# A change to a kernel

A Trainium2 kernel in Tile for eight cores. Each change is traced through the code before it is run; then its result is given, and at the end why.

## The inputs

From the reference program:

~~~python
kernel_name = 'mk_xattn_ffn_d1_seqx_r4_1a51a3'
~~~

The reference program's inputs, by name, type and shape, before any split over the cores:

~~~text
x: bfloat16 [4, 512, 512]
ctx_2048: bfloat16 [4, 512, 512]
L0_xattn_Wh: bfloat16 [4, 128, 128]
L0_xattn_wg_w: bfloat16 [512, 512]
L0_xattn_wo_w: bfloat16 [512, 512]
L0_xattn_gn_gamma: bfloat16 [512]
L0_xattn_gn_beta: bfloat16 [512]
L0_ffn_Wg: bfloat16 [16, 512]
L0_ffn_W1: bfloat16 [16, 352, 512]
L0_ffn_W3: bfloat16 [16, 352, 512]
L0_ffn_W2: bfloat16 [16, 512, 352]
L0_ffn_Ws1: bfloat16 [704, 512]
L0_ffn_Ws3: bfloat16 [704, 512]
L0_ffn_Ws2: bfloat16 [512, 704]
~~~

## The kernel

This version passes the check below.

~~~python
import numpy as np
import ml_dtypes
from contextlib import ExitStack
import concourse.bass as bass
from concourse import mybir
from concourse.masks import make_identity
BF = mybir.dt.bfloat16
F32 = mybir.dt.float32
I32 = mybir.dt.int32
ALU = mybir.AluOpType
ACT = mybir.ActivationFunctionType
AX = mybir.AxisListType
PE = mybir.EngineType.PE
GROUPS = [list(range(8))]
H, HD, S, D, NB = 4, 128, 512, 512, 4
CAP = 64
LN_EPS = 1e-5
GN_EPS = 1e-3
CH = (0, 128, 224)
SCH = (0, 128, 256, 384, 512, 576)
def input_shard_spec():
    e = ("core_a", "core_b", "hbm")
    return {
        "x": (None, e, None),
    }
def decay_table():
    gam = 1.0 - 2.0 ** (-5.0 - np.arange(H, dtype=np.float64))
    idx = np.arange(S, dtype=np.float64)
    expo = idx[None, :] - idx[:, None]
    dm = np.where(expo[None] <= 0, gam[:, None, None] ** np.minimum(expo, 0)[None], 0.0)
    dm = dm / np.sqrt(dm.sum(-1))[:, None, :] / np.sqrt(HD)
    t = dm.reshape(H, 8, 32, 2, 4, 128).transpose(1, 5, 0, 4, 3, 2)
    t = np.ascontiguousarray(t).reshape(8, 128, H * 4 * 64)
    odd = np.broadcast_to((np.arange(8) % 2)[:, None, None], (8, 128, 2)) ^ np.array([0, 1])
    return np.concatenate([t, odd], axis=2).astype(ml_dtypes.bfloat16)
def kernel(tc, ins, outs):
    with ExitStack() as es:
        es.enter_context(tc.manual_schedule(engines={PE}))
        body(tc, ins, outs[0], es)
def body(tc, ins, out, es):
    nc = tc.nc
    V, A, G, T, SP = nc.vector, nc.scalar, nc.gpsimd, nc.tensor, nc.sync
    mtab = nc.inline_tensor(decay_table(), name="decay_table")
    cp = es.enter_context(tc.sbuf_pool(name="const", bufs=1))
    bg = es.enter_context(tc.sbuf_pool(name="big", bufs=2))
    wk = es.enter_context(tc.sbuf_pool(name="work", bufs=2))
    pp = es.enter_context(tc.psum_pool(name="psum", bufs=7))
    pw = es.enter_context(tc.psum_pool(name="psumw", bufs=1))
    def ps(shape, dt=F32):
        return pp.tile(shape, dt, name="ps", tag="ps")
    A.preload_act_table_set("natural_log_exp_and_others")
    epst = cp.tile([128, 2], F32, name="epst")
    V.memset(epst[:, 0:1], LN_EPS)
    V.memset(epst[:, 1:2], GN_EPS)
    wz = cp.tile([128, 512], BF, name="wz")
    V.memset(wz[:], 0.0)
    wps = pw.tile([128, 512], F32, name="wps")
    def warm(n, cols=512):
        for _ in range(n):
            T.matmul(wps[:, 0:cols], lhsT=wz[:, 0:128], rhs=wz[:, 0:cols], start=True, stop=True)
    x_sb = cp.tile([128, 2, D], BF, name="x_sb")
    SP.dma_start(out=x_sb[:], in_=ins["x"][:].rearrange("b (s a) d -> (b s) a d", a=2))
    whT = cp.tile([128, H * HD], BF, name="whT")
    SP.dma_start_transpose(out=whT[:], in_=ins["L0_xattn_Wh"][:].rearrange("h d e -> (h d) e"))
    ctx = bg.tile([128, NB, 4, D], BF, name="ctx", tag="big")
    for b in range(NB):
        SP.dma_start(out=ctx[:, b], in_=ins["ctx_2048"][b].rearrange("(j p) d -> p j d", p=128))
    pid = SP.partition_id()
    wg = cp.tile([128, 4, D], BF, name="wg")
    SP.dma_start(out=wg[:], in_=ins["L0_xattn_wg_w"][:].rearrange("(k p) n -> p k n", p=128))
    mtp = cp.tile([128, H * 4 * 64 + 2], BF, name="mtp")
    SP.dma_start(out=mtp[:], in_=mtab[bass.ds(pid, 1)].rearrange("a p f -> (a p) f"))
    mt = mtp[:, 0:H * 256].rearrange("p (h j s) -> p h j s", h=H, j=4)
    gb = cp.tile([8, 128], BF, name="gb")
    SP.dma_start(out=gb[0:4, :], in_=ins["L0_xattn_gn_gamma"][:].rearrange("(k p) -> k p", p=128))
    SP.dma_start(out=gb[4:8, :], in_=ins["L0_xattn_gn_beta"][:].rearrange("(k p) -> k p", p=128))
    wh = cp.tile([128, H, HD], BF, name="wh")
    SP.dma_start(out=wh[:], in_=ins["L0_xattn_Wh"][:].rearrange("h d e -> d h e"))
    wo = cp.tile([128, 4, D], BF, name="wo")
    SP.dma_start(out=wo[:], in_=ins["L0_xattn_wo_w"][:].rearrange("(k p) n -> p k n", p=128))
    wgT = cp.tile([128, 4, 16], BF, name="wgT")
    SP.dma_start_transpose(out=wgT[:], in_=ins["L0_ffn_Wg"][:])
    ws1T = cp.tile([128, 4, 704], BF, name="ws1T")
    ws3T = cp.tile([128, 4, 704], BF, name="ws3T")
    ws2T = cp.tile([128, 6, D], BF, name="ws2T")
    SP.dma_start_transpose(out=ws1T[:], in_=ins["L0_ffn_Ws1"][:])
    SP.dma_start_transpose(out=ws3T[:], in_=ins["L0_ffn_Ws3"][:])
    SP.dma_start_transpose(out=ws2T[:, 0:5], in_=ins["L0_ffn_Ws2"][:, 0:640])
    SP.dma_start_transpose(out=ws2T[:, 5], in_=ins["L0_ffn_Ws2"][:, 576:704])
    w1T = cp.tile([128, 4, 704], BF, name="w1T")
    w3T = cp.tile([128, 4, 704], BF, name="w3T")
    w2T = cp.tile([128, 3, 2 * D], BF, name="w2T")
    for w, n in ((w1T, "L0_ffn_W1"), (w3T, "L0_ffn_W3")):
        SP.dma_start_transpose(out=w[:], in_=ins[n][bass.ds(pid * 2, 2)].rearrange("e i d -> (e i) d"))
    w2f = ins["L0_ffn_W2"][bass.ds(pid * 2, 2)].rearrange("e d i -> (e d) i")
    SP.dma_start_transpose(out=w2T[:, 0:2], in_=w2f[:, 0:256])
    SP.dma_start_transpose(out=w2T[:, 2], in_=w2f[:, 224:352])
    ident = cp.tile([128, 128], BF, name="ident")
    make_identity(nc, ident[:])
    tri = cp.tile([128, 128], BF, name="tri")
    G.memset(tri[:], 1.0)
    G.affine_select(out=tri[:], in_=tri[:], compare_op=ALU.is_gt, fill=0.0, base=0,
                    pattern=[[1, 128]], channel_multiplier=-1)
    G.affine_select(out=tri[:], in_=tri[:], compare_op=ALU.not_equal, fill=-128.0, base=0,
                    pattern=[[1, 128]], channel_multiplier=-1)
    avg = cp.tile([128, 128], BF, name="avg")
    G.memset(avg[:], 1.0 / D)
    slot = cp.tile([128, CAP, 16], BF, name="slot")
    G.iota(slot[:], pattern=[[1, CAP], [0, 16]], base=-128, channel_multiplier=0, allow_small_or_imprecise_dtypes=True)
    gm8 = cp.tile([128, 2, 8], F32, name="gm8")
    V.memset(gm8[:], -1.0)
    def rstd_of(dst, var, eps):
        A.activation(dst, var, ACT.Ln, bias=epst[:, eps:eps + 1])
        A.activation(dst, dst, ACT.Exp, scale=-0.5)
    def moments(src):
        st = wk.tile([128, 6], F32, name="st")
        V.bn_stats(st[:], src)
        mv = wk.tile([128, 2], F32, name="mv")
        V.bn_aggr(mv[:], st[:])
        rs = wk.tile([128, 1], F32, name="rs")
        rstd_of(rs[:], mv[:, 1:2], 0)
        return mv, rs
    def transpose_tokens(dst, src):
        p = ps([128, 4, 2, 128], BF)
        for bp in range(2):
            for k in range(4):
                T.transpose(p[:, k, bp, :], src[:, bp, k * 128:(k + 1) * 128], ident[:])
        V.tensor_copy(dst, p[:].rearrange("p k b t -> p k (b t)"))
    warm(9)
    pg = ps([128, H, 128])
    for h in range(H):
        T.matmul(pg[:, h], lhsT=whT[:, h * 128:(h + 1) * 128], rhs=whT[:, h * 128:(h + 1) * 128],
                 start=True, stop=True)
    gm = cp.tile([128, H, 128], BF, name="gm")
    A.copy(gm[:], pg[:])
    xn = cp.tile([128, 2, D], BF, name="xn")
    for a in range(2):
        mv, rs = moments(x_sb[:, a])
        V.tensor_scalar(xn[:, a], x_sb[:, a], mv[:, 0:1], rs[:], ALU.subtract, ALU.mult)
    warm(2)
    xnT = cp.tile([128, 4, 256], BF, name="xnT")
    transpose_tokens(xnT[:], xn)
    ctxT = bg.tile([128, NB, H, S], BF, name="ctxT", tag="big")
    def flip_ctx(b):
        for hh in range(2):
            p = ps([128, 2, 4, 128], BF)
            for h in range(2):
                for j in range(4):
                    c0 = (2 * hh + h) * 128
                    T.transpose(p[:, h, j], ctx[:, b, j, c0:c0 + 128], ident[:])
            dst = ctxT[:, b, 2 * hh:2 * hh + 2].rearrange("p h t -> p (h t)")
            src = p[:].rearrange("p h j t -> p (h j t)")
            if hh == 0 or b == 3:
                V.tensor_copy(dst, src)
            else:
                A.copy(dst, src)
    flip_ctx(0)
    qT = cp.tile([128, H, 256], BF, name="qT")
    for hh in range(2):
        p = ps([128, 2, 256])
        for h in range(2):
            T.matmul(p[:, h], lhsT=gm[:, 2 * hh + h], rhs=xnT[:, 2 * hh + h], start=True, stop=True)
        A.copy(qT[:, 2 * hh:2 * hh + 2], p[:])
    for b in range(1, NB):
        flip_ctx(b)
    pgb = ps([128, 8], BF)
    wT = cp.tile([128, 4, 256], BF, name="wT")
    at = cp.tile([128, H, 4, 64], BF, name="at")
    uT = cp.tile([128, H, 256], BF, name="uT")
    def scores(h):
        p = ps([128, 4, 64])
        for j in range(4):
            for b in range(NB):
                T.matmul(p[:, j], lhsT=ctxT[:, b, h, j * 128:(j + 1) * 128],
                         rhs=qT[:, h].rearrange("p (a t) -> p a t", a=2)[:, :, b * 32:(b + 1) * 32],
                         start=b == 0, stop=b == 3)
        tm = wk.tile([128, 4, 64], BF, name="tm")
        A.activation(tm[:], p[:], ACT.Abs)
        tb = wk.tile([128, 4, 64], BF, name="tb")
        V.tensor_tensor(tb[:], tm[:], mt[:, h], ALU.mult)
        V.tensor_scalar(at[:, h], tb[:], 1.0, None, ALU.max)
    def mix(h):
        p = ps([128, 2, 128])
        for b in range(NB):
            for j in range(4):
                T.matmul(p[:, :, b * 32:(b + 1) * 32], lhsT=ctx[:, b, j, h * 128:(h + 1) * 128], rhs=at[:, h, j],
                         start=j == 0, stop=j == 3)
        A.copy(uT[:, h], p[:].rearrange("p a t -> p (a t)"))
    gbT = cp.tile([128, 8], F32, name="gbT")
    wG = cp.tile([128, 4, 256], BF, name="wG")
    wB = cp.tile([128, 4, 256], BF, name="wB")
    wsum = cp.tile([128, H], F32, name="wsum")
    wbar = cp.tile([128, H, 128], BF, name="wbar")
    wc = cp.tile([128, H, 128], BF, name="wc")
    po = [ps([128, 2, 256]) for _ in range(2)]
    def project(h):
        for g in range(H):
            T.matmul(po[g // 2][:, g % 2], lhsT=wc[:, h] if g == h else wbar[:, h], rhs=uT[:, h],
                     start=h == 0 and g % 2 == 0, stop=h == 3 and g % 2 == 1, skip_group_check=True)
    px = [ps([128, D]) for _ in range(2)]
    def gate():
        for kk in range(2):
            p = ps([128, 2, 256])
            for k2 in range(2):
                for k in range(4):
                    c0 = (2 * kk + k2) * 128
                    T.matmul(p[:, k2], lhsT=wg[:, k, c0:c0 + 128], rhs=xnT[:, k], start=k == 0, stop=k == 3)
            A.activation(wT[:, 2 * kk:2 * kk + 2], p[:], ACT.Relu)
    def shift(a):
        for k in range(4):
            T.matmul(px[a][:], lhsT=wB[:, k, a * 128:(a + 1) * 128], rhs=wo[:, k], start=False, stop=False)
    scores(0)
    scores(1)
    T.transpose(pgb[:], gb[:], ident[0:8, 0:8])
    V.tensor_copy(gbT[:], pgb[:])
    V.tensor_reduce(wsum[:], wh[:], AX.X, ALU.add)
    G.tensor_scalar(wbar[:], wsum[:].unsqueeze(2).broadcast_to([128, H, 128]), -1.0 / D, None, ALU.mult)
    G.tensor_tensor(wc[:], wbar[:], wh[:], ALU.add)
    scores(2)
    scores(3)
    mix(0)
    mix(1)
    gate()
    project(0)
    mix(2)
    project(1)
    mix(3)
    project(2)
    for k in range(4):
        V.tensor_scalar(wG[:, k], wT[:, k], gbT[:, k:k + 1], None, ALU.mult)
        V.tensor_scalar(wB[:, k], wT[:, k], gbT[:, 4 + k:5 + k], None, ALU.mult)
    for a in range(2):
        T.matmul(px[a][:], lhsT=ident[:], rhs=x_sb[:, a], start=True, stop=False)
    project(3)
    pv = ps([128, 256])
    t1 = cp.tile([128, 4, 256], BF, name="t1")
    shift(0)
    for g in range(2):
        sq = wk.tile([128, 2, 256], BF, name="sq")
        A.activation(sq[:], po[g][:], ACT.Square)
        for h in range(2):
            T.matmul(pv[:], lhsT=avg[:], rhs=sq[:, h], start=g + h == 0, stop=g + h == 2)
        V.tensor_tensor(t1[:, 2 * g:2 * g + 2], po[g][:], wG[:, 2 * g:2 * g + 2], ALU.mult)
    rv = cp.tile([128, 256], F32, name="rv")
    A.activation(rv[:], pv[:], ACT.Ln, bias=epst[:, 1:2])
    rb = cp.tile([128, 256], BF, name="rb")
    A.activation(rb[:], rv[:], ACT.Exp, scale=-0.5)
    zT = cp.tile([128, 4, 256], BF, name="zT")
    shift(1)
    for g in range(2):
        V.tensor_tensor(zT[:, 2 * g:2 * g + 2], t1[:, 2 * g:2 * g + 2],
                        rb[:].unsqueeze(1).broadcast_to([128, 2, 256]), ALU.mult)
    for a in range(2):
        for k in range(4):
            T.matmul(px[a][:], lhsT=zT[:, k, a * 128:(a + 1) * 128], rhs=wo[:, k], start=False, stop=k == 3)
    oddf = cp.tile([128, 2], F32, name="oddf")
    G.tensor_copy(oddf[:], mtp[:, H * 256:H * 256 + 2])
    wgP = cp.tile([128, 4, 8, 2], BF, name="wgP")
    wgt = cp.tile([128, 4, 8, 2], BF, name="wgt")
    wg4 = wgT[:].rearrange("p k (s e) -> p k s e", e=2)
    G.tensor_scalar(wgt[:], wg4, oddf[:, 1:2], None, ALU.mult)
    for e in range(2):
        G.tensor_scalar(wgP[:, :, :, e], wg4[:, :, :, 1 - e], oddf[:, 0:1], None, ALU.mult)
    G.tensor_tensor(wgP[:], wgP[:], wgt[:], ALU.add)
    G.memset(ws2T[0:64, 5], 0.0)
    G.memset(w2T[0:32, 2], 0.0)
    xn2 = cp.tile([128, 2, D], BF, name="xn2")
    x1 = cp.tile([128, 2, D], F32, name="x1")
    warm(3)
    xn2T = cp.tile([128, 4, 256], BF, name="xn2T")
    cw = cp.tile([128, 2, 16], BF, name="cw")
    f = cp.tile([128, 2, 16], BF, name="f")
    hold = []
    def normalise(a):
        mv, rs = moments(px[a][:])
        if a == 0:
            V.tensor_scalar(xn2[:, 0], px[0][:], mv[:, 0:1], rs[:], ALU.subtract, ALU.mult)
        else:
            nb = wk.tile([128, 1], F32, name="nb")
            V.scalar_tensor_tensor(nb[:], mv[:, 0:1], -1.0, rs[:], ALU.mult, ALU.mult)
            A.activation(xn2[:, 1], px[1][:], ACT.Identity, bias=nb[:], scale=rs[:])
    def logits(a):
        p = ps([128, 4, 128], BF)
        for k in range(4):
            T.transpose(p[:, k], xn2[:, a, k * 128:(k + 1) * 128], ident[:])
        V.tensor_copy(xn2T[:, :, a * 128:(a + 1) * 128], p[:])
        warm(2)
        pl = ps([128, 16])
        for k in range(4):
            T.matmul(pl[:], lhsT=xn2T[:, k, a * 128:(a + 1) * 128], rhs=wgP[:, k].rearrange("p s e -> p (s e)"),
                     start=k == 0, stop=k == 3)
        return pl
    def route(a, pl):
        rt = lambda n, w: wk.tile([128, w], F32, name=n)
        mx = rt("mx", 1)
        V.tensor_reduce(mx[:], pl[:], AX.X, ALU.max, negate=True)
        ex = rt("ex", 16)
        A.activation(ex[:], pl[:], ACT.Exp, bias=mx[:])
        V.tensor_reduce(gm8[:, a, 0:4], ex[:].rearrange("p (g e) -> p g e", g=4), AX.X, ALU.max)
        g8 = rt("g8", 8)
        V.max(g8[:], gm8[:, a])
        mk = rt("mk", 16)
        V.scalar_tensor_tensor(mk[:].rearrange("p (g e) -> p g e", g=4),
                               gm8[:, a, 0:4].unsqueeze(2).broadcast_to([128, 4, 4]), g8[:, 1:2],
                               ex[:].rearrange("p (g e) -> p g e", g=4), ALU.is_ge, ALU.mult)
        m8 = rt("m8", 8)
        V.max(m8[:], mk[:])
        V.tensor_scalar(f[:, a], mk[:], m8[:, 3:4], None, ALU.is_ge)
        return ex, mk
    def weights(a, ex, mk):
        rt = lambda n, w: wk.tile([128, w], F32, name=n)
        sm = rt("sm", 1)
        V.tensor_reduce(sm[:], ex[:], AX.X, ALU.add)
        rc = rt("rc", 1)
        V.reciprocal(rc[:], sm[:])
        V.scalar_tensor_tensor(cw[:, a], mk[:], rc[:], f[:, a], ALU.mult, ALU.mult)
    hs = cp.tile([128, 6, 256], BF, name="hs")
    acc = cp.tile([128, 2, D], F32, name="acc")
    def shared_up(c):
        p = ps([128, 2, 256])
        for i, w in enumerate((ws1T, ws3T)):
            for k in range(4):
                T.matmul(p[:, i], lhsT=w[:, k, SCH[c]:SCH[c] + 128], rhs=xn2T[:, k], start=k == 0, stop=k == 3)
        sl = wk.tile([128, 256], BF, name="sl")
        A.activation(sl[:], p[:, 0], ACT.Silu)
        V.tensor_tensor(hs[:, c], sl[:], p[:, 1], ALU.mult)
    def shared_down(a):
        p = ps([128, D])
        for c in range(6):
            T.matmul(p[:], lhsT=hs[:, c, a * 128:(a + 1) * 128], rhs=ws2T[:, c], start=c == 0, stop=c == 5)
        V.tensor_tensor(acc[:, a], p[:], x1[:, a], ALU.add)
    rk = cp.tile([128, 2, 16], BF, name="rk")
    sel = [cp.tile([128, CAP, 16], BF, name=f"sel{i}") for i in range(2)]
    xs = [cp.tile([128, 8, 4, 128], BF, name=f"xs{i}") for i in range(2)]
    xr = [cp.tile([128, 8, 4, 128], BF, name=f"xr{i}") for i in range(2)]
    def select(a):
        pr = ps([128, 16])
        T.matmul(pr[:], lhsT=tri[:], rhs=f[:, a], start=True, stop=True)
        V.tensor_copy(rk[:, a], pr[:])
        V.tensor_tensor(sel[a][:], slot[:], rk[:, a].unsqueeze(1).broadcast_to([128, CAP, 16]), ALU.is_equal)
    def by_slot(t):
        return t[:].rearrange("p c (s e) -> p s e c", e=2)
    def pack(a):
        for k in range(4):
            for g in range(2):
                p = ps([128, 4, 128])
                T.matmul(p[:].rearrange("p s (e c) -> p s e c", e=2), lhsT=xn2[:, a, k * 128:(k + 1) * 128],
                         rhs=by_slot(sel[a])[:, 4 * g:4 * g + 4], start=True, stop=True)
                if g == 0 or k == 3:
                    A.copy(xs[a][:, 4 * g:4 * g + 4, k], p[:])
                else:
                    V.tensor_copy(xs[a][:, 4:8, k], p[:])
        with tc.collective(replica_groups=GROUPS, shared_outs=[xr[a][:]], sems=1, stream=f"xr{a}") as cc:
            (recv,) = cc.sems
            inc = cc.remote_dma_broadcast_einops(
                xr[a][:].rearrange("p r k c -> p r (k c)"), xs[a][:].rearrange("p s k c -> p s (k c)"),
                remote_sem=recv, rearrange="R p S f -> S p R f")
            cc.wait_inc(recv, inc, acquire=[xr[a][:]])
    ret = [cp.tile([128, 8, 128], BF, name=f"ret{i}") for i in range(2)]
    def weigh(a):
        sw = wk.tile([128, CAP, 16], BF, name="sw")
        V.tensor_tensor(sw[:], sel[a][:], cw[:, a].unsqueeze(1).broadcast_to([128, CAP, 16]), ALU.mult)
        sw2 = wk.tile([128, 8, 2, CAP], BF, name="sw2")
        G.tensor_copy(sw2[:], by_slot(sw))
        return sw2
    def weigh_flip(a, sw2):
        p = ps([128, 8, 128], BF)
        for r in range(8):
            T.transpose(p[:, r], sw2[:, r].rearrange("p e c -> p (e c)"), ident[:])
        V.tensor_copy(ret[a][:], p[:])
    def picked(a, e, k):
        base = xr[a][:, 0, k]
        lead = tuple(base.ap[0])
        if e == 0:
            return bass.AP(base.tensor, base.offset, [lead, (1024, 4), (512 + CAP, 2), (1, CAP)])
        return bass.AP(base.tensor, base.offset + 512, [lead, (1024, 4), (CAP - 512, 2), (1, CAP)])
    def up(a, e):
        hT = wk.tile([128, 3, 512], BF, name="hT", bufs=3)
        for c in range(3):
            pa = []
            for w in (w1T, w3T):
                p = ps([128, 512])
                for k in range(4):
                    c0 = e * 352 + CH[c]
                    T.matmul(p[:].rearrange("p (j q c) -> p j q c", q=2, c=CAP), lhsT=w[:, k, c0:c0 + 128],
                             rhs=picked(a, e, k), start=k == 0, stop=k == 3)
                pa.append(p)
            sl = wk.tile([128, 512], BF, name="sle")
            A.activation(sl[:], pa[0][:], ACT.Silu)
            V.tensor_tensor(hT[:, c], sl[:], pa[1][:], ALU.mult)
        return hT
    ys = [cp.tile([128, 1, 8, D], BF, name="ys0"), cp.tile([128, 2, 8, D // 2], BF, name="ys1")]
    def down(a, e, hT, cb=0):
        n = ys[a].shape[3]
        for j in range(4):
            p = ps([128, n])
            for c in range(3):
                T.matmul(p[:], lhsT=hT[:, c, j * 128:(j + 1) * 128],
                         rhs=w2T[:, c, e * D + cb * n:e * D + (cb + 1) * n], start=c == 0, stop=c == 2)
            A.copy(ys[a][0:64, cb, 2 * j + e], p[0:64])
            V.tensor_copy(ys[a][64:128, cb, 2 * j + 1 - e], p[64:128])
    rcv = bg.tile([128, 2, 8 * D], BF, name="rcv", tag="big")
    fa = bg.tile([128, 2, 8 * D], BF, name="fa", tag="big")
    fin = [cp.tile([128, D], BF, name=f"fin{i}") for i in range(2)]
    def block(t, a, cb):
        n = ys[a].shape[3]
        return t[:, a, cb * 8 * n:(cb + 1) * 8 * n].rearrange("p (r f) -> p r f", r=8)
    def to_owner(a, cb=0):
        dst = block(rcv, a, cb)
        with tc.collective(replica_groups=GROUPS, shared_outs=[dst], sems=1, stream=f"rcv{a}{cb}") as cc:
            (recv,) = cc.sems
            inc = cc.remote_dma_broadcast_einops(dst, ys[a][:, cb], remote_sem=recv, rearrange="R p S f -> S p R f")
            cc.wait_inc(recv, inc, acquire=[dst])
    def finish(a, cb=0):
        n = ys[a].shape[3]
        src, dst, cols = block(rcv, a, cb), block(fa, a, cb), slice(cb * n, (cb + 1) * n)
        p = ps([128, n])
        for r in range(8):
            T.matmul(p[:], lhsT=ret[a][:, r], rhs=src[:, r], start=r == 0, stop=r == 7)
        V.tensor_tensor(fin[a][:, cols], p[:], acc[:, a, cols], ALU.add)
        with tc.collective(replica_groups=GROUPS, shared_outs=[dst], sems=1, stream=f"fa{a}{cb}") as cc:
            (recv,) = cc.sems
            inc = cc.remote_dma_broadcast_einops(dst, fin[a][:, cols], remote_sem=recv, repeat="R p f -> S p R f")
            cc.wait_inc(recv, inc, acquire=[dst])
    def store(a, cb=0):
        n = ys[a].shape[3]
        src = block(fa, a, cb)
        return [(SP if b % 2 == 0 else A).dma_start(
            out=out[b].rearrange("(r s a) d -> a s r d", a=2, s=32)[a][:, :, cb * n:(cb + 1) * n],
            in_=src[b * 32:(b + 1) * 32]) for b in range(NB)]
    normalise(0)
    normalise(1)
    pls = [logits(0), logits(1)]
    rs = [route(a, pls[a]) for a in range(2)]
    for a in range(2):
        A.copy(x1[:, a], px[a][:])
    shared_up(0)
    select(0)
    shared_up(1)
    select(1)
    pack(0)
    pack(1)
    for a in range(2):
        weights(a, *rs[a])
    for c in range(2, 6):
        shared_up(c)
    sw = [weigh(a) for a in range(2)]
    h0 = up(0, 0)
    weigh_flip(0, sw[0])
    h1 = up(0, 1)
    down(0, 0, h0)
    down(0, 1, h1)
    to_owner(0)
    weigh_flip(1, sw[1])
    h0 = up(1, 0)
    shared_down(0)
    h1 = up(1, 1)
    finish(0)
    down(1, 0, h0, 0)
    down(1, 1, h1, 0)
    to_owner(1, 0)
    down(1, 0, h0, 1)
    down(1, 1, h1, 1)
    to_owner(1, 1)
    shared_down(1)
    warm(4)
    finish(1, 0)
    finish(1, 1)
    store(0)
    store(1, 0)
    store(1, 1)
~~~

## The check

Each version is built for the chip and then run in the instruction-level simulator with its race detector on. The run must end, and the outputs must be finite and agree with the reference within bounds. A version can fail by a data race, a semaphore race, a deadlock, NaN or inf, wrong values, a read of memory that it has not written, or a refusal by the build. The simulator fills memory that was never written with NaN and refuses most reads of bytes that still belong to an earlier tile. Tile gives a tile its slot at its first write; tiles of one tag take their slots in the order in which the code first writes them, while other ready work may be reordered; a deadlock over slots is found when the kernel is built. The race detector takes semaphore waits and drains, with what follows from them, as order. Queue order serves between TensorE's matmuls and transposes, except in the row-tile case below; on another engine it does not order a compute instruction's write after an earlier compute instruction's read, whatever the distance. It also counts as data races, when nothing orders them, two engines on one PSUM bank and 32-partition quadrant, reads included; two matmuls from different row tiles of one tiling mode into one bank and quadrant; and two Pool instructions in which different Q7 cores both read or both write the same 16 partitions, the cores being counted from each operand's start partition. A wait on an engine's compute instruction covers its earlier compute instructions. Most reads of SBUF or PSUM bytes last written under another tensor's name are refused, padding included.

## Change 1, to the kernel above

~~~diff
--- before.py
+++ after.py
@@ -44,6 +44,7 @@
     cp = es.enter_context(tc.sbuf_pool(name="const", bufs=1))
     bg = es.enter_context(tc.sbuf_pool(name="big", bufs=2))
     wk = es.enter_context(tc.sbuf_pool(name="work", bufs=2))
+    fb = es.enter_context(tc.sbuf_pool(name="spill", bufs=1))
     pp = es.enter_context(tc.psum_pool(name="psum", bufs=7))
     pw = es.enter_context(tc.psum_pool(name="psumw", bufs=1))
     def ps(shape, dt=F32):
@@ -329,6 +330,66 @@
         for c in range(6):
             T.matmul(p[:], lhsT=hs[:, c, a * 128:(a + 1) * 128], rhs=ws2T[:, c], start=c == 0, stop=c == 5)
         V.tensor_tensor(acc[:, a], p[:], x1[:, a], ALU.add)
+    over = cp.tile([128, 1], I32, name="over")
+    def count_over():
+        p = ps([128, 2, 16])
+        T.matmul(p[:], lhsT=avg[:], rhs=f[:], start=True, stop=True)
+        top = wk.tile([128, 1], F32, name="top")
+        V.tensor_reduce(top[:], p[:], AX.XY, ALU.max)
+        V.tensor_scalar(over[:], top[:], (CAP + 0.5) / D, None, ALU.is_gt)
+    def serve_over():
+        n = nc.values_load(over[0:1, 0:1], min_val=0, max_val=1)
+        with tc.If(n > 0):
+            wres = cp.tile([128, 2, 8, 2], F32, name="wres")
+            V.scalar_tensor_tensor(wres[:].rearrange("p a s e -> p a (s e)"), rk[:], float(CAP - 128), cw[:],
+                                   ALU.is_ge, ALU.mult)
+            wex = cp.tile([128, 2, 8, 2], F32, name="wex")
+            V.tensor_scalar(wex[:], wres[:], oddf[:, 1:2], None, ALU.mult)
+            for e in range(2):
+                V.scalar_tensor_tensor(wex[:, :, :, e], wres[:, :, :, 1 - e], oddf[:, 0:1], wex[:, :, :, e],
+                                       ALU.mult, ALU.add)
+            wcol = wex[:].rearrange("p a s e -> p a (s e)")
+            with tc.For_i(0, 16, 1) as i:
+                wT13 = []
+                for n_, nm in (("L0_ffn_W1", "n1"), ("L0_ffn_W3", "n3")):
+                    nat = fb.tile([128, 3, D], BF, name="nat", tag="nat")
+                    for c in range(3):
+                        SP.dma_start(out=nat[:, c], in_=ins[n_][bass.ds(i, 1), CH[c]:CH[c] + 128]
+                                     .rearrange("e i d -> (e i) d"))
+                    wt = fb.tile([128, 4, 384], BF, name="wt" + nm)
+                    for c in range(3):
+                        p = ps([128, 4, 128], BF)
+                        for k in range(4):
+                            T.transpose(p[:, k], nat[:, c, k * 128:(k + 1) * 128], ident[:])
+                        V.tensor_copy(wt[:, :, c * 128:(c + 1) * 128], p[:])
+                    wT13.append(wt)
+                nat2 = fb.tile([128, 4, 352], BF, name="nat2")
+                SP.dma_start(out=nat2[:], in_=ins["L0_ffn_W2"][bass.ds(i, 1)]
+                             .rearrange("e (k p) i -> p (e k) i", p=128))
+                wt2 = fb.tile([128, 3, D], BF, name="wt2")
+                for c in range(3):
+                    p = ps([128, 4, 128], BF)
+                    for k in range(4):
+                        T.transpose(p[:, k], nat2[:, k, CH[c]:CH[c] + 128], ident[:])
+                    V.tensor_copy(wt2[:, c], p[:].rearrange("p k d -> p (k d)"))
+                G.memset(wt2[0:32, 2], 0.0)
+                ho = fb.tile([128, 3, 256], BF, name="ho")
+                for c in range(3):
+                    p = ps([128, 2, 256])
+                    for w in range(2):
+                        for k in range(4):
+                            T.matmul(p[:, w], lhsT=wT13[w][:, k, c * 128:(c + 1) * 128], rhs=xn2T[:, k],
+                                     start=k == 0, stop=k == 3)
+                    so = fb.tile([128, 256], BF, name="so")
+                    A.activation(so[:], p[:, 0], ACT.Silu)
+                    V.tensor_tensor(ho[:, c], so[:], p[:, 1], ALU.mult)
+                for a in range(2):
+                    p = ps([128, D])
+                    for c in range(3):
+                        T.matmul(p[:], lhsT=ho[:, c, a * 128:(a + 1) * 128], rhs=wt2[:, c],
+                                 start=c == 0, stop=c == 2)
+                    V.scalar_tensor_tensor(acc[:, a], p[:], wcol[:, a, bass.ds(i, 1)], acc[:, a],
+                                           ALU.mult, ALU.add)
     rk = cp.tile([128, 2, 16], BF, name="rk")
     sel = [cp.tile([128, CAP, 16], BF, name=f"sel{i}") for i in range(2)]
     xs = [cp.tile([128, 8, 4, 128], BF, name=f"xs{i}") for i in range(2)]
@@ -442,6 +503,7 @@
     pack(1)
     for a in range(2):
         weights(a, *rs[a])
+    count_over()
     for c in range(2, 6):
         shared_up(c)
     sw = [weigh(a) for a in range(2)]
@@ -454,7 +516,9 @@
     weigh_flip(1, sw[1])
     h0 = up(1, 0)
     shared_down(0)
+    shared_down(1)
     h1 = up(1, 1)
+    serve_over()
     finish(0)
     down(1, 0, h0, 0)
     down(1, 1, h1, 0)
@@ -462,8 +526,7 @@
     down(1, 0, h0, 1)
     down(1, 1, h1, 1)
     to_owner(1, 1)
-    shared_down(1)
-    warm(4)
+    warm(8)
     finish(1, 0)
     finish(1, 1)
     store(0)
~~~

### Trace

1. The diff, hunk by hunk.
   - A pool `fb` ("spill", bufs=1) is opened for the whole body.
   - `over` ([128,1] I32) joins `cp`. `count_over` uses one `ps` tile and a work tile `top`.
   - `serve_over` reads `over` into a register. Under `tc.If` it allocates `wres` and `wex` in `cp`, and in a 16-trip `For_i` it allocates `nat`, `wtn1`, `wtn3`, `nat2`, `wt2`, `ho` and `so` in `fb`. It updates `acc`.
   - `count_over()` runs after `weights`. `shared_down(1)` moves ahead of `up(1, 1)`. `serve_over()` runs before `finish(0)`. `warm(4)` becomes `warm(8)`.

2. The counting. `T.matmul(p[:], lhsT=avg[:], rhs=f[:], ...)` has `avg` filled with 1/512 and `f` holding zeros and ones, all exact in BF16. The output is [128,2,16], 128 bytes of one bank. Each entry is count/512 on every partition. `V.tensor_reduce(top[:], p[:], AX.XY, ALU.max)` takes the largest over both halves and 16 experts, and the threshold is 64.5/512. Count 64 gives 0, count 65 gives 1. `f[:, 0]` and `f[:, 1]` are both written by `route` before `count_over`. `over` is written on all partitions and read at `over[0:1, 0:1]`. It closes.

3. Is the overflow test in `wres` right? `rk` is `tri` times `f`: the number of earlier selected tokens, minus 128 where the token itself is selected. Selected rank 63 gives -65, and rank 64 gives -64. The test is `is_ge` against 64-128 = -64, so ranks 64 and up pass. Unselected tokens have `rk` of 0 or more and pass too, but their `cw` is 0, since `weights` multiplies by `f`. That closes it.

4. Expert order. `wgP` holds `wg4` times odd[1] plus the swapped columns times odd[0]. `wex` does the same: `wres` times `oddf[:, 1:2]`, then adds `wres[:, :, :, 1 - e]` times `oddf[:, 0:1]`. A swap applied twice restores true order, so `wcol[:, a, bass.ds(i, 1)]` is expert i. `wres` is read, not overwritten, by the two e trips.

5. The loop body, trip i=0; trips 7 and 15 differ only in the DRAM index. Chunks are CH = 0, 128, 224, and rows 224:352 stay inside 352. `nat` is [128,3,512] and each c writes all 128 partitions. Each transposed `p` is [128,4,128] BF16, 1024 bytes, one bank. `wt` is filled at c*128 up to 384. `nat2` [128,4,352] is filled by one DMA with d split as (k p). `wt2[:, 2]` holds columns 224:352, and `G.memset(wt2[0:32, 2], 0.0)` removes 224:256, which chunk 1 already covers. `ho` is [128,3,256] and its matmuls have K=128. `nat` is reused by tag for W3; its second first-write waits on the PE reads of the first, which are already issued. No circular wait appears.

6. Operand legality. `scalar_tensor_tensor` on `acc` has one PSUM tensor input, one SBUF input and a [128,1] pointer scalar. The other PSUM sources go to V or A; GpSimd touches only `wt2` in SBUF. Every SBUF operand of the V instructions starts at partition 0. This closes.

7. The moved `shared_down(1)`. It reads `hs[:, c]` for six c, all written by the `shared_up` calls before `weigh`, and `x1[:, 1]`, copied before them. It writes `acc[:, 1]` before `serve_over` adds to it, and `finish(1, ...)` reads later. Order is by tile dependencies. `warm(8)` rewrites `wps` on one engine.

8. Space. Does a permanent pool of this size fit? The const tiles in bytes, grouped:
   - epst through wo: 8+1024+2048+1024+4096+2052+256+1024+4096 = 15628.
   - wgT and FFN weights: 128+5632+5632+6144+5632+5632+6144 = 34944, running 50572.
   - ident, tri, avg, slot, gm8: 2880, running 53452.
   - gm through uT: 1024+6×2048 = 13312, running 66764.
   - gbT through zT: 32+4096+16+2048+2048+1024+512+2048 = 11824, running 78588.
   - oddf through f: 8+256+2048+4096+2048+128 = 8584, running 87172.
   - hs, acc, rk, sel: 3072+4096+64+4096 = 11328, running 98500.
   - xs, xr, ret, ys, fin: 16384+16384+4096+16384+2048 = 55296, total 153796.

9. The other pools. `big` has one tag of 16384 with two slots: 32768. `work` has large tags tm 512, tb 512, sq 1024, sl 512, sw 2048, sw2 2048 and sle 1024, 7680 doubled to 15360. `hT` is 3072×3 = 9216. The small tags sum to 244 bytes, 488 doubled. The passing kernel thus holds 153796+32768+25064 = 211628 bytes per partition before any padding.

10. The limit. The Trainium skill's SBUF page gives 224 KiB active less 16 KiB of DMA-descriptor scratch, about 208 KiB usable. The passing kernel fits with about 1,200 bytes spare, consistent with that figure; rounding small tiles to 32 bytes would add about 436 and still fit.

11. The addition. `nat` 3×512×2 = 3072, `wtn1` 3072, `wtn3` 3072, `nat2` 4×352×2 = 2816, `wt2` 3072, `ho` 1536, `so` 512: 17152. `wres` and `wex` are 128 each, `over` 4, `top` 8 for two slots: 268. The new total is 211628+17420 = 229048, past about 208 KiB by about 16,100 bytes. Against the bare 229376 it would be 328 bytes under unpadded, and about 190 over with 32-byte rounding.

12. Could slots be shared to save it? `fb` is entered on `es` and lives to the end, as do `cp`, `bg` and `wk`. Here tiles share slots only within a tag, and the `fb` tags are distinct apart from `nat` and `so`. `tc.If` being untaken at run time does not help, since its tiles are placed at build time. No removed tile offsets the growth.

13. Weighing. The arithmetic, expert order, PSUM use and moved reads all close. The space total does not: it passes the usable size by about 16 KB on every schedule, and it is met at build, before any run. Doubt remains only over whether the builder keeps the whole 16 KiB scratch reserved. The forecast is a refusal by the build for lack of SBUF space.

Verdict before the run: the build refuses it (chance of passing: 24 in 100).

### Result

The version was refused by the build.

~~~text
ValueError: Not enough space for pool "spill" with 16.75 kb per partition, max_allocated=0 in MemoryType.SB. There was 0.40625 kb per partition left
Pool allocated at kernel.py:57
~~~

## Trying a fix

Steps 11 to 13 found it: pool "spill" asks for 16.75 kb, step 11's 17152 bytes, and 0.40625 kb, 416 bytes, was left. The seven `fb` tiles need bytes already owned; `wo`, `wg`, `ws1T`, `ws3T`, `ws2T`, `hs` and `rb` have their last readers before `serve_over()`.

~~~diff
--- before.py
+++ after.py
@@ -45,5 +45,4 @@
     bg = es.enter_context(tc.sbuf_pool(name="big", bufs=2))
     wk = es.enter_context(tc.sbuf_pool(name="work", bufs=2))
-    fb = es.enter_context(tc.sbuf_pool(name="spill", bufs=1))
     pp = es.enter_context(tc.psum_pool(name="psum", bufs=7))
     pw = es.enter_context(tc.psum_pool(name="psumw", bufs=1))
@@ -352,10 +351,9 @@
             with tc.For_i(0, 16, 1) as i:
                 wT13 = []
-                for n_, nm in (("L0_ffn_W1", "n1"), ("L0_ffn_W3", "n3")):
-                    nat = fb.tile([128, 3, D], BF, name="nat", tag="nat")
+                for n_, wt in (("L0_ffn_W1", ws1T[:, :, 0:384]), ("L0_ffn_W3", ws3T[:, :, 0:384])):
+                    nat = wo[:, 0:3]
                     for c in range(3):
                         SP.dma_start(out=nat[:, c], in_=ins[n_][bass.ds(i, 1), CH[c]:CH[c] + 128]
                                      .rearrange("e i d -> (e i) d"))
-                    wt = fb.tile([128, 4, 384], BF, name="wt" + nm)
                     for c in range(3):
                         p = ps([128, 4, 128], BF)
@@ -364,8 +362,8 @@
                         V.tensor_copy(wt[:, :, c * 128:(c + 1) * 128], p[:])
                     wT13.append(wt)
-                nat2 = fb.tile([128, 4, 352], BF, name="nat2")
-                SP.dma_start(out=nat2[:], in_=ins["L0_ffn_W2"][bass.ds(i, 1)]
+                nat2 = wg[:, :, 0:352]
+                SP.dma_start(out=nat2, in_=ins["L0_ffn_W2"][bass.ds(i, 1)]
                              .rearrange("e (k p) i -> p (e k) i", p=128))
-                wt2 = fb.tile([128, 3, D], BF, name="wt2")
+                wt2 = ws2T[:, 0:3]
                 for c in range(3):
                     p = ps([128, 4, 128], BF)
@@ -374,5 +372,5 @@
                     V.tensor_copy(wt2[:, c], p[:].rearrange("p k d -> p (k d)"))
                 G.memset(wt2[0:32, 2], 0.0)
-                ho = fb.tile([128, 3, 256], BF, name="ho")
+                ho = hs[:, 0:3]
                 for c in range(3):
                     p = ps([128, 2, 256])
@@ -381,5 +379,5 @@
                             T.matmul(p[:, w], lhsT=wT13[w][:, k, c * 128:(c + 1) * 128], rhs=xn2T[:, k],
                                      start=k == 0, stop=k == 3)
-                    so = fb.tile([128, 256], BF, name="so")
+                    so = rb
                     A.activation(so[:], p[:, 0], ACT.Silu)
                     V.tensor_tensor(ho[:, c], so[:], p[:, 1], ALU.mult)
~~~

The pool and its 17152 bytes vanish, and the other pools already fitted with 416 bytes left. Each view has the old shape, lies in a tile with no later reader outside the block, and is rewritten before it is read, so only ordinary write-after-read waits arise. No slot changes hands. The main doubt is a second fault hidden behind the refusal: the register load, the conditional loop or its dynamic slices have not been built yet. Chance of passing: 66 in 100.

The patched version passed the check.

The run confirms that the other pools and the build's layout fit once the seven `fb` tiles are views, and that the build accepts the conditional loop; it was not a run on a chip. No result shows whether `n > 0` was taken, so the arm's arithmetic over the reused bytes may be unexercised. The patch cures the fault for the check. It gives up separate buffers: the arm's first writes now wait for the old tiles' readers.

## Why change 1 failed

The deciding rule comes from the message: a pool's whole size must fit beside the pools still open. `cp`, `bg` and `wk` stay open to the end, and `tc.If` saves nothing, because the message charges the pool in full. Before the change there was no fourth SBUF pool, and unpadded the kernel stood just under the roughly 208 KiB that the Trainium skill's SBUF page calls usable.

On a chip. The build refuses this version, so no program exists and nothing reaches a chip.

The trace in hindsight. The forecast was right, and step 11's sum for `fb` decided it. Step 5 has a slip that did not touch the forecast: it says that trips 7 and 15 differ only in the DRAM index, but the SBUF column read by `wcol[:, a, bass.ds(i, 1)]` changes with `i` too. Step 12 looked for sharing only through tags; the patched version shares bytes by writing into tiles whose last readers have passed. The sums recount: 153796 for `const`, 32768 for `big`, 25064 for `work`, 268 of small additions, and 436 bytes of 32-byte rounding for the passing kernel. With 520 bytes of rounding after the change, 576 would be left under 212992; the message leaves 160 fewer, which no printed line explains. Step 13's open doubt, whether the 16 KiB scratch is withheld, is settled closely: without it about 16 KiB more would have remained.

To carry over. When a change adds an SBUF pool to a kernel whose pools all stay open to the end, add up every tag's bytes times its bufs against about 208 KiB per partition, and count tiles inside a runtime branch in full.
